# A change to a kernel

A Trainium2 kernel in raw Bass. Each change is traced through the code before it is run; then its result is given, and at the end why.

## The inputs

From the reference program:

~~~python
kernel_name = 'mk_hybrid_d1_jaxref_r8_18f616'
~~~

The reference program's inputs, by name, type and shape:

~~~text
L0_attn_a_x: float32 [16, 256, 128]
L0_attn_a_c_attn_w: float32 [384, 128]
L0_attn_a_c_attn_b: float32 [384]
L0_attn_a_q2l_w: float32 [32, 8]
L0_attn_a_q2l_b: float32 [32]
L0_attn_a_kv2l_w: float32 [32, 8]
L0_attn_a_kv2l_b: float32 [32]
L0_attn_a_l2o_w: float32 [8, 32]
L0_attn_a_l2o_b: float32 [8]
L0_attn_a_wqk_w: float32 [32, 32]
L0_attn_a_wqk_b: float32 [32]
L0_attn_a_cproj_w: float32 [128, 128]
L0_attn_a_cproj_b: float32 [128]
L0_attn_b_Wq: float32 [128, 128]
L0_attn_b_bq: float32 [128]
L0_attn_b_Wk: float32 [128, 128]
L0_attn_b_bk: float32 [128]
L0_attn_b_Wv: float32 [128, 128]
L0_attn_b_bv: float32 [128]
L0_attn_b_Wo: float32 [128, 128]
L0_attn_b_bo: float32 [128]
L0_ffn_gate_w: float32 [128, 8]
L0_ffn_gate_b: float32 [8]
L0_ffn_w1: float32 [8, 128, 512]
L0_ffn_b1: float32 [8, 512]
L0_ffn_w2: float32 [8, 512, 128]
L0_ffn_b2: float32 [8, 128]
~~~

## The kernel

This version passes the check below. Parts that the changes do not touch are left out, as marked.

~~~python
from contextlib import ExitStack
import itertools
import numpy as np
import concourse.bass as bass
from concourse import mybir
F32 = mybir.dt.float32
F32R = mybir.dt.float32r
BF16 = mybir.dt.bfloat16
F16 = mybir.dt.float16
I32 = mybir.dt.int32
ALU = mybir.AluOpType
ACT = mybir.ActivationFunctionType
AX = mybir.AxisListType.X
P = 128
B, S, D = 16, 256, 128
T = B * S
NT = T // P
H, HD, L = 16, 8, 32
G = 4
CH = 512
NCH = T // CH
CT = CH // P
UNITS = 8
E, F = 8, 512
FT = F // P
ROWS = 256
RB = ROWS // P
TILES = 2 * T // ROWS + E - 1
BLOCKS = TILES * RB
NH = NT // 2
# ... lines 31 to 38 left out
_COLS = {}
# ... lines 40 to 46 left out
CONST_W = _at
KEPT_W = _COLS["head_mask"][0]
# ... lines 49 to 76 left out
class Order:
    def __init__(self, eng, sem):
        self.eng, self.sem, self.base, self.n = eng, sem, 0, 0
    def did(self, ins):
        self.n += 1
        return ins.then_inc(self.sem, 1)
    def settle(self):
        self.eng.wait_ge(self.sem, self.n + self.base)
    def then(self, ins):
        self.did(ins)
        self.settle()
# ... lines 88 to 94 left out
    def __init__(self, kind, g, c, bank, by_act=("query", "key", "query2", "out_t", "gate_t")):
        self.kind, self.g, self.c, self.bank = kind, g, c, bank
# ... lines 97 to 103 left out
        s.before = last.get(s.bank)
# ... lines 105 to 109 left out
    return {(s.kind, s.g, s.c): s for s in steps}
def extras(units, bank, by_act):
# ... lines 112 to 118 stand in the diff
    def __init__(self):
        self.prologue = [Step(k, g, 0, bank) for k, g, bank in self.FIRST]
        self.project, self.second, self.close = [], [], []
        for unit in range(NCH * UNITS):
# ... lines 123 to 136 left out
def statistics_a(unit):
    c, u = divmod(unit, UNITS)
    if u == 2:
        return c + 2 if c + 2 < NCH else None
    if u == 6:
        return c - 1 if c else None
    return 1 if unit == 0 else None
# ... lines 144 to 152 left out
class Plan:
    FIRST = [("prep", 0, 7), ("query", 0, 6), ("key", 0, 5), ("query", 1, 7), ("key", 1, 6), ("value", 0, 4)]
# ... lines 155 to 162 left out
        self.prologue = [Step(k, g, 0, bank, self.BY_ACT) for k, g, bank in self.FIRST]
        self.early, self.late = [], []
        for unit in range(NCH * UNITS):
# ... lines 166 to 213 left out
def program(nc, x, c_attn_w, c_attn_b, q2l_w, q2l_b, kv2l_w, kv2l_b, l2o_w, l2o_b, wqk_w, wqk_b, cproj_w, cproj_b,
            Wq, bq, Wk, bk, Wv, bv, Wo, bo, gate_w, gate_b, w1, b1, w2, b2, const, out):
    x_tiles = x.rearrange("b s d -> (b s) d").rearrange("(t p) d -> p t d", p=P)
# ... lines 217 to 220 left out
    with ExitStack() as ctx:
        def sb(name, shape, dt=F32, scope=ctx):
            return scope.enter_context(nc.sbuf_tensor(name, shape, dt))
        def sem(name):
            return ctx.enter_context(nc.semaphore(name))
        X = sb("X", [P, NT, D])
        C = sb("C", [P, KEPT_W])
        ident = C[:, _COLS["ident"][0]:_COLS["ident"][1]]
        def con(name, rows=P):
            at, end = _COLS[name]
            return C[0:rows, at:end] if end <= KEPT_W else C_prep[0:rows, at - KEPT_W:end - KEPT_W]
        ident_b = sb("ident_b", [P, P], BF16)
        causal_b = sb("causal_b", [P, P], BF16)
        before_b = sb("before_b", [P, P], BF16)
# ... lines 235 to 237 left out
        gate = sb("gate", [P, E])
        gate_bias = sb("gate_bias", [P, E])
# ... lines 240 to 243 left out
        scratch1 = sb("scratch1", [1, 1])
        scratch2 = sb("scratch2", [1, 1])
# ... lines 246 to 250 left out
        sel_r = sb("sel_r", [P, P], F32R)
        layers = {}
        for name in "ab":
            layers[name] = dict(
                hi=[sb(f"{name}_proj{m}_hi", [P, H * L], F32R) for m in range(2)],
                lo=[sb(f"{name}_proj{m}_lo", [P, H * L], F32R) for m in range(2)],
                v_hi=sb(f"{name}_v_hi", [P, D], F32R), v_lo=sb(f"{name}_v_lo", [P, D], F32R),
                bias=sb(f"{name}_bias", [P, 2, G]), v_bias=sb(f"{name}_v_bias", [P, D]),
                out_w=sb(f"{name}_out_w", [P, D]), out_b=sb(f"{name}_out_b", [P, D]))
        minus_bias = sb("minus_bias", [P, 2, G])
        wqk_blk = sb("wqk_blk", [P, P])
        wqk_bias = sb("wqk_bias", [P, 1])
        b1_cols = sb("b1_cols", [P, E * FT])
        logit = sb("logit", [P, NT, E])
        slot_of = sb("slot_of", [P, 2 * NT], I32)
        lane_no = sb("lane_no", [P, P], F16)
        block_no = sb("block_no", [P, BLOCKS], F16)
        first_hot, second_hot = sb("first_hot", [P, NT, E]), sb("second_hot", [P, NT, E])
        chosen_b = sb("chosen_b", [P, NT, E], BF16)
        rest, work = sb("rest", [P, NH, E]), sb("work", [P, NH, E])
        top = [sb(f"top{k}", [P, NT]) for k in range(3)]
        gap, gap_exp, exp_sum = (sb(name, [P, NT]) for name in ("gap", "gap_exp", "exp_sum"))
        rank = sb("rank", [P, NH + 1, E])
        count = sb("count", [P, 2, E])
        count_i = sb("count_i", [P, 2, E], I32)
        tiles_of, tiles_to, tiles_from = (sb(name, [P, 3, E]) for name in ("tiles_of", "tiles_to", "tiles_from"))
        zeros = sb("zeros", [P, 3 * E])
        jump = sb("jump", [P, 8, E])
        slot_f = sb("slot_f", [P, 2, NT])
        block_i = sb("block_i", [P, 2, NT], I32)
        block_f = sb("block_f", [P, 2, NT])
        lane_f = sb("lane_f", [P, 2, NT])
        lane_hot = sb("lane_hot", [P, 2 * NH, P], F16)
        block_hot = sb("block_hot", [P, 2 * NH, BLOCKS], F16)
        table1 = sb("table1", [P, FIRST_BLOCKS])
        table2 = sb("table2", [P, 2, BLOCKS])
        source = sb("source", [P, BLOCKS], I32)
        emap_f = sb("emap_f", [1, TILES, 3 * E])
        emap_s = sb("emap_s", [1, 4, TILES])
        expert_of = sb("expert_of", [1, TILES], I32)
        weight = [sb(f"weight{k}", [P, NT]) for k in range(2)]
        got = sb("got", [P, 2 * CT, D])
        v_aug = sb("v_aug", [P, 2, CT, H, L])
        with ExitStack() as att:
            x_hi = sb("x_hi", [P, 2, CH], F32R, att)
            x_lo = sb("x_lo", [P, 2, CH], F32R, att)
            M = sb("M", [P, 2, P], F32, att)
            PT = sb("PT", [P, 2, 2, 3, 2, P], F32, att)
            o_t = sb("o_t", [P, 2, CH], F32, att)
            Y = sb("Y", [P, CT, D], F32, att)
            inv_sum = sb("inv_sum", [P, 2 * H], F32, att)
# ... lines 302 to 319 left out
        with ExitStack() as moe:
            xg = sb("xg", [P, 4, RB, D], F32, moe)
# ... lines 322 to 324 left out
            w1_lo = sb("w1_lo", [P, 2, F], F32R, moe)
            hid = sb("hid", [P, 2, FT, ROWS], F32, moe)
            b2_rows = sb("b2_rows", [P, E, D], F32, moe)
            y_rows = sb("y_rows", [P, 4, RB, D], F32, moe)
        with ExitStack() as prep:
            C_prep = sb("C_prep", [P, CONST_W - KEPT_W], F32, prep)
            cw = sb("cw", [P, 3, D], F32, prep)
            cp = sb("cp", [P, D], F32, prep)
            wb = sb("wb", [P, 4, D], F32, prep)
            wo_turned = sb("wo_turned", [P, D], F32, prep)
            cp_turned = sb("cp_turned", [P, D], F32, prep)
            q2l_t = sb("q2l_t", [HD, L], F32, prep)
            kv2l_t = sb("kv2l_t", [HD, L], F32, prep)
            kv2l_n = sb("kv2l_n", [L, HD], F32, prep)
            l2o_t = sb("l2o_t", [L, HD], F32, prep)
            wqk_t = sb("wqk_t", [L, L], F32, prep)
            b3 = sb("b3", [P, 3], F32, prep)
            lat_b = sb("lat_b", [L, 3], F32, prep)
            l2o_row = sb("l2o_row", [1, HD], F32, prep)
            rep = sb("rep", [P, 104], F32, prep)
            m_t = sb("m_t", [HD, HD], F32, prep)
            blk = [sb(f"blk{k}", [P, H, L], F32, prep) for k in range(2)]
            blk_v = sb("blk_v", [P, H, HD], F32, prep)
            blk_vb = sb("blk_vb", [P, H, HD], F32, prep)
            kvb_rep = sb("kvb_rep", [L, P], F32, prep)
            ones = sb("ones", [P, P], F32, prep)
# ... lines 351 to 362 stand in the diff
        constant_ready = sem("constant_ready")
        wo_ready = sem("wo_ready")
        pe_prep = sem("pe_prep")
        dve_prep = sem("dve_prep")
        dve_own = sem("dve_own")
        att_sems = {n: {k: sem(f"{n}_{k}") for k in (
            "w_ready", "freed_act", "freed_dve", "hi_ready", "queries_ready", "keys_ready", "s_ready", "max_ready", "mt_ready",
            "st_ready", "exp_done", "masked", "pv_ready", "o_copied", "ln_ready", "var_ready", "rstd_ready", "root_ready", "biased")} for n in "ab"}
        att_sems["a"].update({k: sem(f"a_{k}") for k in (
            "mt_copied", "queries_swapped", "keys_swapped", "straight_ready", "queries_roped", "keys_roped", "key_hi_ready", "query_hi_ready")})
        att_sems["b"].update({k: sem(f"b_{k}") for k in ("aug_ready", "queries_minus")})
        moe_sems = {n: {k: sem(f"m{n}_{k}") for k in (
# ... lines 375 to 377 left out
            *(f"got{k}" for k in range(2 * CT)), "got_used")} for n in "12"}
        kept = {n: [sem(f"kept{h}_{n}") for h in range(2)] for n in "ab"}
# ... lines 380 to 400 stand in the diff
                    sp.wait_ge(m["ln_ready"], nth)
                    sp.dma_start(normed_tiles[:, bass.ds(c * CT, CT), :], xn[:, :, :]).then_inc(kept[n][c // 4], 16)
                for c in range(NCH):
                    keep(c, gate_norm_b(c))
                sp.wait_ge(attended[n], 1)
                sp.dma_start(b2_rows[:, :, :].rearrange("p e d -> p (e d)"), b2.rearrange("e d -> (e d)").partition_broadcast(P)).then_inc(me["bias_ready"], 16)
                for i in range(TILES):
                    r = i % 4
                    sp.wait_ge(me["y_ready"], i + 1)
                    sp.dma_start(rows_out[bass.ds(i * ROWS, ROWS), :].rearrange("(b p) d -> p b d", p=P), y_rows[:, r, :, :]).then_inc(me[f"stored{r}"], 16)
            for c in range(NCH):
                sp.wait_ge(moe_sems["2"]["got_used"], 2 * CT * (c + 1))
# ... lines 413 to 415 left out
        def _(pool):
            nc.gpsimd.memset(neg_half[:, :], -0.5).then_inc(constant_ready, 1)
            pool.wait_ge(constant_ready, 1)
            def root(m, nth, which=0):
                pool.wait_ge(m["var_ready"], nth)
                nc.gpsimd.tensor_tensor(rstd[:, which, :], var_eps[:, which, :], neg_half[:, :], ALU.pow).then_inc(m["root_ready"], 1)
                pool.wait_ge(m["root_ready"], nth)
                nc.gpsimd.tensor_tensor(shift[:, which, :], neg_mean[:, which, :], rstd[:, which, :], ALU.mult).then_inc(m["rstd_ready"], 1)
# ... lines 424 to 431 left out
                nc.gpsimd.tensor_tensor(xs, xs, w["out_b"][:, :].unsqueeze(1).broadcast_to([P, CT, D]), ALU.add).then_inc(m["biased"], 1)
            def attention_a():
# ... lines 434 to 436 left out
                def start_rope(s):
                    which = 0 if s.kind == "query" else 1
                    pool.wait_ge(m["freed_act"], s.freed)
                    nc.gpsimd.tensor_tensor(two(straight[:, which, :]), two(whole[:, which, :]), con("cos").unsqueeze(1).broadcast_to([P, 2, S]),
                                            ALU.mult).then_inc(m["straight_ready"], 1)
                    turned[0] += 1
                def end_rope(s):
# ... lines 444 to 446 left out
                    dst = k_w[:, :] if which else q_rope[:, s.g % 2, :]
                    nc.gpsimd.tensor_tensor(dst, straight[:, which, :], swapped[:, which, :],
                                            ALU.add).then_inc(m["keys_roped" if which else "queries_roped"], 1)
# ... lines 450 to 456 stand in the diff
                        end_rope(s)
                        if (s.kind, s.g) == ("key", 0):
# ... lines 459 to 507 left out
            def experts(n):
# ... lines 509 to 527 left out
                        gather_results(n, *results_at(i))
                if n == "1":
# ... lines 530 to 537 stand in the diff
                nc.gpsimd.tensor_copy(turned_pairs(wo_turned[:, :], p2), pairs(wb[:, 3, :], p2)).then_inc(wo_ready, 1)
                nc.gpsimd.tensor_copy(turned_pairs(cp_turned[:, :], p2), pairs(cp[:, :], p2)).then_inc(wo_ready, 1)
# ... lines 540 to 546 left out
        def _(dve):
# ... lines 548 to 552 left out
            def end_statistics(m, which=0):
# ... lines 554 to 558 left out
                v.tensor_scalar(var_eps[:, which, :].unsqueeze(2), mv[:, which, :, 1:2], EPS, None, ALU.add).then_inc(m["var_ready"], 1)
            def statistics(m, c, which=0):
                tile_statistics(c, range(CT), which)
                end_statistics(m, which)
            own.then(v.memset(v_aug[:, :, :, :, :].rearrange("p a t h l -> p (a t h) l"), 0.0))
            for s2 in range(2):
                column = v_aug[:, :, :, :, 16 * s2 + HD:16 * s2 + HD + 1].rearrange("p a t (p2 s2 j) l -> p (a t) p2 s2 (j l)", p2=2, s2=2)
                for p2 in range(2):
                    own.did(v.memset(column[:, :, p2, s2, :], 1.0))
            own.did(v.memset(ones[:, :], 1.0))
            own.did(v.memset(ones_b[:, :], 1.0))
            own.did(v.memset(zeros[:, :], 0.0))
# ... lines 571 to 576 stand in the diff
            own.did(v.tensor_scalar(lat_b[:, 2:3], lat_b[:, 2:3], float(L) ** -0.5, None, ALU.mult))
            own.settle()
            v.memset(scratch1[:, :], 0.0).then_inc(dve_prep, 1)
            dve.wait_ge(pe_prep, 1)
            v.tensor_copy(m_t[:, :], bank[0][0:HD, 0:HD]).then_inc(dve_prep, 1)
            dve.wait_ge(pe_prep, 2)
            own.then(v.tensor_copy(rep[:, :], bank[1][:, 0:104]))
            mask_h = con("head_mask").unsqueeze(2).broadcast_to([P, H, L])
            for k, lo_ in ((0, 0), (1, L)):
                own.did(v.tensor_tensor(blk[k][:, :, :], rep[:, lo_:lo_ + L].unsqueeze(1).broadcast_to([P, H, L]), mask_h, ALU.mult))
            own.did(v.tensor_tensor(wqk_blk[:, :].rearrange("p (j l) -> p j l", j=G),
                                    rep[:, 2 * L:3 * L].unsqueeze(1).broadcast_to([P, G, L]),
                                    con("group_mask").unsqueeze(2).broadcast_to([P, G, L]), ALU.mult))
# ... lines 590 to 595 stand in the diff
            la, lb = layers["a"], layers["b"]
# ... lines 597 to 638 stand in the diff
                    dve.wait_ge(m["hi_ready"], s.c + 1)
                    v.tensor_tensor(x_lo[:, s.c % 2, :], at, x_hi[:, s.c % 2, :].bitcast(F32), ALU.subtract).then_inc(m["freed_dve"], 1)
                elif s.kind == "value":
                    dve.wait_ge(m["w_ready"], s.made)
                    heads = lambda ap: ap.rearrange("p (p2 s2 j d) -> p p2 s2 j d", p2=2, s2=2, j=G)
                    for p2 in range(2):
                        for s2 in range(2):
                            ins = v.tensor_tensor(
# ... lines 647 to 652 left out
                    v.scalar_tensor_tensor(qs[:, s.c % 2, s.g, :, :].rearrange("p b s -> p (b s)"), at, w["bias"][:, 0, s.g:s.g + 1],
                                           minus[:, 0, :].bitcast(F32), ALU.add, ALU.add).then_inc(m["freed_dve"], 1)
# ... lines 655 to 687 left out
            def pair_max(m, unit, pair):
                dve.wait_ge(m["s_ready"], 2 * unit + pair + 1)
                banks, cols = slice(2 - 2 * pair, 4 - 2 * pair), slice((2 - 2 * pair) * L, (4 - 2 * pair) * L, L)
# ... lines 691 to 791 left out
                own.then(v.tensor_tensor(emap_f[:, 0:EARLY, 0:E], con("block_no", 1)[:, 0:EARLY].unsqueeze(2).broadcast_to([1, EARLY, E]),
                                         tiles_to[0:1, full, :].unsqueeze(1).broadcast_to([1, EARLY, E]), ALU.is_ge))
# ... lines 794 to 799 left out
                own.then(v.tensor_tensor(emap_f[:, at, :], con("block_no", 1)[:, at].unsqueeze(2).broadcast_to([1, n, 3 * E]),
                                         every.unsqueeze(1).broadcast_to([1, n, 3 * E]), ALU.is_ge))
# ... lines 802 to 831 left out
            def close(m, w, plan, n):
# ... lines 833 to 844 left out
                v.memset(scratch1[:, :], 0.0).then_inc(attended[n], 1)
                dve.wait_ge(attended[n], 1)
            def attention_a():
                m, w, plan = att_sems["a"], layers["a"], PlanA()
                def swap(s):
                    which = 0 if s.kind == "query" else 1
                    dve.wait_ge(m["freed_act"], s.freed)
                    own.then(v.stream_shuffle(swapped[:, which, :], whole[:, which, :], [l + 1 - 2 * (l % 2) for l in range(L)]))
                    pair = swapped[:, which, :].rearrange("p (b s) -> p b s", b=2)
                    v.tensor_tensor(pair, pair, con("sin").unsqueeze(1).broadcast_to([P, 2, S]),
                                    ALU.mult).then_inc(m["keys_swapped" if which else "queries_swapped"], 1)
                def query_low(i):
# ... lines 857 to 871 stand in the diff
                        closing(m, w, plan.extra[unit - 1], True)
                    if unit + 1 < NCH * UNITS:
# ... lines 874 to 876 left out
                    if unit + 1 < NCH * UNITS:
                        pair_max(m, unit + 1, 1)
# ... lines 879 to 884 stand in the diff
                    if plan.project[unit]:
                        swap(plan.project[unit])
                    route_first(m, w, moe_sems["1"], plan, unit)
                close(m, w, plan, "a")
            def attention_b():
                m, w, plan = att_sems["b"], layers["b"], Plan()
                def join_max(unit):
                    c, u = divmod(unit, UNITS)
                    dve.wait_ge(m["mt_ready"], unit + 1)
                    v.tensor_tensor(q_aug[:, :, :], PS[:, 0:2, 3 * P:4 * P],
                                    qs[:, c % 2, u % G, u // G, :].bitcast(F32).rearrange("p (b q) -> p b q", b=2), ALU.add).then_inc(m["aug_ready"], 1)
# ... lines 896 to 1003 left out
            def add_expert_rows(n, c, rows, settle=True):
                m = moe_sems[n]
                for k in rows:
# ... lines 1007 to 1011 left out
                    ins = v.scalar_tensor_tensor(xs, got[:, k, :], weight[which][:, bass.ds(t, 1)], xs, ALU.mult, ALU.add)
# ... lines 1013 to 1023 left out
        def _(act):
# ... lines 1025 to 1050 left out
            def attention_a():
                m, w, plan = att_sems["a"], layers["a"], PlanA()
                def step(st):
# ... lines 1054 to 1060 left out
                    elif st.kind == "query2":
# ... lines 1062 to 1064 left out
                        s.activation(q_w[:, :], at, ACT.Identity, bias=wqk_bias[:, 0:1]).then_inc(m["freed_act"], 1)
# ... lines 1066 to 1073 left out
                    act.wait_ge(m["mt_ready"], unit + 1)
                    s.activation(max_t[:, :, :], PS[:, 0:2, 3 * P:4 * P], ACT.Copy).then_inc(m["mt_copied"], 1)
# ... lines 1076 to 1082 stand in the diff
                    copy_max(unit)
                    if plan.second[unit]:
# ... lines 1085 to 1144 left out
            def experts(n):
# ... lines 1146 to 1153 left out
                def gelu(i):
# ... lines 1155 to 1160 left out
                        act.wait_ge(m["down_ready"], i - 1)
                    for k in range(FT):
# ... lines 1163 to 1168 stand in the diff
                gelu(0)
                for i in range(TILES):
                    if i + 2 < TILES:
                        turned_high(i + 2)
                    if i + 1 < TILES:
                        gelu(i + 1)
# ... lines 1175 to 1187 stand in the diff
            attention_a()
            experts("1")
# ... lines 1190 to 1192 left out
        def _(pe):
            t_ = nc.tensor
            pe.wait_ge(dve_prep, 1)
            t_.matmul(bank[0][0:HD, 0:HD], kv2l_n[:, :], l2o_t[:, :], start=True, stop=True).then_inc(pe_prep, 1)
            pe.wait_ge(dve_prep, 2)
            for k, (lhs, rhs) in enumerate(((con("rep8", HD), q2l_t), (con("rep8", HD), kv2l_t), (con("rep32", L), wqk_t))):
                t_.matmul(bank[1][:, k * L:(k + 1) * L], lhs, rhs[:, :], start=True, stop=True)
            t_.matmul(bank[1][:, 3 * L:3 * L + HD], con("rep8", HD), m_t[:, :], start=True, stop=True).then_inc(pe_prep, 1)
            pe.wait_ge(dve_prep, 3)
            for k in range(2):
                t_.matmul(bank[k][:, :], cw[:, k, :], blk[k][:, :, :].rearrange("p h l -> p (h l)"), start=True, stop=True).then_inc(pe_prep, 1)
            t_.matmul(bank[4][:, 0:D], cw[:, 2, :], blk_v[:, :, :].rearrange("p h d -> p (h d)"), start=True, stop=True)
            t_.matmul(bank[4][:, D:2 * D], ones[:, :], blk_vb[:, :, :].rearrange("p h d -> p (h d)"), start=True, stop=False)
# ... lines 1206 to 1225 stand in the diff
                return t_.matmul(o, w_hi, x_lo, start=False, stop=True, skip_group_check=True)
            def bank_free(m, s):
                if s.before and s.before.by_act:
                    pe.wait_ge(m["freed_act"], s.before.freed)
                elif s.before:
                    pe.wait_ge(m["freed_dve"], s.before.freed)
# ... lines 1232 to 1243 left out
            def common(m, w, plan, s, nth, batches, moe):
# ... lines 1245 to 1249 left out
                elif s.kind == "value":
                    pe.wait_ge(m["freed_dve"], plan.find("prep", 0, s.c).freed)
                    for t in range(CT):
                        cols = slice(t * P, (t + 1) * P)
                        ins = product(at[:, cols], x_hi[:, s.c % 2, cols], x_lo[:, s.c % 2, cols], w["v_hi"][:, :], w["v_lo"][:, :])
                elif s.kind in ("query", "key"):
                    pe.wait_ge(m["freed_dve"], plan.find("prep", 0, s.c).freed)
                    cols, which = slice(s.g * P, (s.g + 1) * P), 0 if s.kind == "query" else 1
# ... lines 1258 to 1282 left out
            def causal(banks):
                for j in banks:
                    diagonal = bank[j].rearrange("p (a k) -> p a k", k=P)[:, 0:3:2, :]
                    t_.matmul(diagonal, ident_b[:, :], causal_b[:, :].unsqueeze(1).broadcast_to([P, 2, P]), start=True, stop=False,
                              skip_group_check=True)
# ... lines 1288 to 1302 left out
            def attention_a():
# ... lines 1304 to 1310 left out
                        common(m, w, plan, s, norm_b(s.c) if s.kind == "prep" else gate_norm_b(s.c), range(4), moe_sems["1"])
                def phase(unit, pair, next_unit):
                    turned, straight = [(2 * pair + h, 4 + h) for h in range(2)], [(2 - 2 * pair + h, 2 - 2 * pair + h) for h in range(2)]
                    rows = [slice(j * L, (j + 1) * L) for j in range(G)]
                    i, b_ = divmod(unit, 2)
                    i3 = i % 3
                    ni, nb = divmod(next_unit, 2) if next_unit < NCH * UNITS else (None, None)
                    if ni is not None and pair == 0:
                        pe.wait_ge(m["queries_ready"], ni + 1)
                        pe.wait_ge(m["keys_ready"], ni + 1)
                    if unit >= 0 and unit + pair:
                        pe.wait_ge(m["exp_done"], 2 * unit + pair)
                    for term, (q, k, kt, qt) in enumerate(((q_h, k_h, k_h, q_h), (q_l, k_h, k_l, q_h), (q_h, k_l, k_h, q_l))):
                        if ni is not None:
                            for j, at in straight:
                                t_.matmul(bank[at][:, P:3 * P], q[rows[j], ni % 3, nb, P:S], k[rows[j], ni % 3, nb, :], start=False, stop=False, skip_group_check=True)
                        if unit >= 0:
                            for j, at in turned:
                                t_.matmul(bank[at][:, P:3 * P], kt[rows[j], i3, b_, 0:P], qt[rows[j], i3, b_, :], start=(term == 0), stop=False, skip_group_check=True)
                        if ni is not None:
                            for j, at in straight:
                                ins = t_.matmul(bank[at][:, 0:P], q[rows[j], ni % 3, nb, 0:P], k[rows[j], ni % 3, nb, 0:P], start=False, stop=(term == 2), skip_group_check=True)
                            if term == 2:
                                ins.then_inc(m["s_ready"], 1)
                        if unit >= 0:
                            for j, at in turned:
                                t_.matmul(bank[at][:, 0:P], kt[rows[j], i3, b_, P:S], qt[rows[j], i3, b_, P:S], start=False, stop=False, skip_group_check=True)
                    if unit >= 0:
                        pe.wait_ge(m["mt_copied"], unit + 1)
                        for j, at in turned:
                            t_.matmul(bank[at][:, P:3 * P], sel_r[rows[j], :], max_t[rows[j], :, :].rearrange("p b q -> p (b q)"), start=False, stop=False, skip_group_check=True)
                        for j, at in turned:
                            ins = t_.matmul(bank[at][:, 0:P], sel_r[rows[j], :], max_t[rows[j], 1, :], start=False, stop=True, skip_group_check=True)
                        ins.then_inc(m["st_ready"], 1)
                def value_product(unit):
                    i, b_ = divmod(unit, 2)
# ... lines 1347 to 1360 stand in the diff
                    if unit + 1 < end:
                        causal((2, 3))
# ... lines 1363 to 1386 left out
                    common(m, w, plan, s, norm_b(s.c) if s.kind == "prep" else gate_norm_b(s.c), (0, 2, 1, 3), moe_sems["2"])
# ... lines 1388 to 1448 left out
            def experts(n):
# ... lines 1450 to 1458 left out
                def up(i):
# ... lines 1460 to 1464 left out
                    for k in range(FT):
                        cols = slice(k * P, (k + 1) * P)
# ... lines 1467 to 1533 left out
~~~

## The check

Each version is built for the chip and then run in the instruction-level simulator with its race detector on. The run must end, and the outputs must be finite and agree with the reference within bounds. A version can fail by a data race, a semaphore race, a deadlock, NaN or inf, wrong values, a read of memory that it has not written, or a refusal by the build. The simulator fills memory that was never written with NaN and refuses most reads of bytes that still belong to an earlier tile.

## Change 1, to the kernel above

~~~diff
--- before.py
+++ after.py
@@ -112,7 +112,7 @@
     return [Step({units[0]: "rank", units[1]: "table"}[unit], 0, 0, bank, by_act) if unit in units else None for unit in range(NCH * UNITS)]
 class PlanA:
     ROUTE = 44
-    FIRST = [("prep", 0, 7), ("query", 0, 6), ("key", 0, 5), ("value", 0, 4), ("query", 1, 7), ("key", 1, 6), ("query2", 0, 5)]
+    FIRST = [("prep", 0, 7), ("query", 0, 6), ("key", 0, 5), ("value", 0, 4), ("query", 1, 7), ("query2", 0, 5), ("key", 1, 6)]
     CLOSE = [("value", 0, 1), ("turn", 1, -1), ("gate_t", 0, -2), ("gate", 0, -2), ("out_t", 0, -1), ("out", 0, -1), ("prep", 0, 2), ("turn", 0, 0)]
     FIRST_CLOSE = [None, None, ("prep", 0, 1), None, ("value", 0, 1), None, ("prep", 0, 2), ("turn", 0, 0)]
     LAST = [("turn", 1, 0, 7), ("gate_t", 0, -1, 0), ("gate", 0, -1, 1), ("out_t", 0, 0, 2), ("out", 0, 0, 3), ("gate_t", 0, 0, 7), ("gate", 0, 0, 0)]
@@ -351,12 +351,18 @@
             pad = [sb(f"pad{k}", [P, H, L], F32, prep) for k in range(2)]
             bqk = sb("bqk", [HD, 2, H], F32, prep)
             bqk_all = sb("bqk_all", [P, 2, G, G], F32, prep)
+            bqk_turned = sb("bqk_turned", [P, 2 * H], F32, prep)
             bias_part = sb("bias_part", [P, 2], F32, prep)
         PS = ctx.enter_context(nc.psum_tensor("PS", [P, 8, 512], F32))
         bank = [PS[:, k, :] for k in range(8)]
         w_bank = bank[6:8]
         r_bank, h_bank, y_bank = bank[6:8], (bank[0:2], bank[2:4]), bank[4:6]
         first_loaded = sem("first_loaded")
+        weights_loaded = sem("weights_loaded")
+        const_loaded = sem("const_loaded")
+        x1_loaded = sem("x1_loaded")
+        x2_loaded = sem("x2_loaded")
+        b1_loaded = sem("b1_loaded")
         x0_loaded = sem("x0_loaded")
         rest_loaded = sem("rest_loaded")
         experts_loaded = sem("experts_loaded")
@@ -380,21 +386,27 @@
         attended = {n: sem(f"attended_{n}") for n in "ab"}
         stored = sem("stored")
         block = ctx.enter_context(nc.Block())
-        N_FIRST, N_REST = 13, 15
+        N_FIRST, N_WEIGHTS, N_REST = 9, 3, 12
         @block.sync
         def _(sp):
-            firsts = [(C_prep[:, :], const[:, KEPT_W:CONST_W]), (kv2l_n[:, :], kv2l_w), (l2o_t[:, :], l2o_w.rearrange("o l -> l o")),
-                      (q2l_t[:, :], q2l_w.rearrange("l d -> d l")), (kv2l_t[:, :], kv2l_w.rearrange("l d -> d l")),
-                      (wqk_t[:, :], wqk_w.rearrange("o l -> l o")),
-                      *((lat_b[:, k:k + 1], v.rearrange("(l a) -> l a", a=1)) for k, v in enumerate((q2l_b, kv2l_b, wqk_b))),
-                      (cw[:, :, :], c_attn_w.rearrange("(s p) c -> p s c", p=P)), (b3[:, :], c_attn_b.rearrange("(s p) -> p s", p=P)),
-                      (l2o_row[:, :], l2o_b.rearrange("(a o) -> a o", a=1)), (cp[:, :], cproj_w)]
-            assert len(firsts) == N_FIRST
+            small = [(kv2l_n[:, :], kv2l_w), (l2o_t[:, :], l2o_w.rearrange("o l -> l o")),
+                     (q2l_t[:, :], q2l_w.rearrange("l d -> d l")), (kv2l_t[:, :], kv2l_w.rearrange("l d -> d l")),
+                     (wqk_t[:, :], wqk_w.rearrange("o l -> l o")),
+                     *((lat_b[:, k:k + 1], v.rearrange("(l a) -> l a", a=1)) for k, v in enumerate((q2l_b, kv2l_b, wqk_b)))]
             with nc.allow_non_contiguous_dma(reason="small transposed weights"):
-                for dst, src in firsts:
+                for dst, src in small:
                     sp.dma_start(dst, src).then_inc(first_loaded, 16)
+                sp.dma_start(l2o_row[:, :], l2o_b.rearrange("(a o) -> a o", a=1)).then_inc(weights_loaded, 16)
+                sp.dma_start(b3[:, :], c_attn_b.rearrange("(s p) -> p s", p=P)).then_inc(weights_loaded, 16)
+            for dst, src in ((cp[:, :], cproj_w), (layers["a"]["out_b"][:, :], cproj_b.partition_broadcast(P)),
+                             (layers["b"]["out_b"][:, :], bo.partition_broadcast(P)), (layers["b"]["v_bias"][:, :], bv.partition_broadcast(P))):
+                sp.dma_start(dst, src).then_inc(rest_loaded, 16)
+            sp.dma_start(X[:, CT:2 * CT, :], x_tiles[:, CT:2 * CT, :]).then_inc(x1_loaded, 16)
+            sp.dma_start(X[:, 2 * CT:NT, :], x_tiles[:, 2 * CT:NT, :]).then_inc(x2_loaded, 16)
             sp.dma_start(W1[:, :].rearrange("p (e f) -> p e f", e=E), w1.rearrange("e d f -> d e f")).then_inc(experts_loaded, 16)
             sp.dma_start(W2[:, :].rearrange("p (e k d) -> p e k d", e=E, k=FT), w2.rearrange("e (k p) d -> p e k d", p=P)).then_inc(experts_loaded, 16)
+            with nc.allow_non_contiguous_dma(reason="biases as columns"):
+                sp.dma_start(b1_cols[:, :].rearrange("p (e k) -> p e k", e=E), b1.rearrange("e (k p) -> p e k", p=P)).then_inc(b1_loaded, 16)
             for n, e_ in (("a", "1"), ("b", "2")):
                 m, me = att_sems[n], moe_sems[e_]
                 def keep(c, nth):
@@ -450,7 +462,6 @@
                 def key_low(i):
                     pool.wait_ge(m["key_hi_ready"], i + 1)
                     nc.gpsimd.tensor_tensor(k_l[:, i % 3, :, :], two(k_w[:, :]), k_h[:, i % 3, :, :].bitcast(F32), ALU.subtract).then_inc(m["keys_ready"], 1)
-                root(m, 1)
                 for s in plan.prologue:
                     if s.kind in ("query", "key"):
                         start_rope(s)
@@ -530,8 +541,9 @@
                     root(att_sems["b"], 1)
                 for r in range(4):
                     pool.wait_ge(m[f"stored{r}"], 16 * len(range(r, TILES, 4)))
+            root(att_sems["a"], 1)
+            pool.wait_ge(const_loaded, 16)
             pool.wait_ge(rest_loaded, 16 * N_REST)
-            pool.wait_ge(first_loaded, 16 * N_FIRST)
             pairs = lambda ap, p2: ap.rearrange("p (a s j d) -> p a s j d", a=2, j=G, s=2)[:, p2, :, :, :]
             turned_pairs = lambda ap, p2: ap.rearrange("p (a j s d) -> p a s j d", a=2, j=G, s=2)[:, p2, :, :, :]
             for p2 in range(2):
@@ -571,6 +583,8 @@
             for k in range(2):
                 own.did(v.memset(pad[k][:, :, :], 0.0))
             own.settle()
+            dve.wait_ge(x0_loaded, 16)
+            statistics(att_sems["a"], 0)
             dve.wait_ge(first_loaded, 16 * N_FIRST)
             own.did(v.tensor_scalar(kvb_rep[:, :], ones[0:L, :], lat_b[:, 1:2], None, ALU.mult))
             own.did(v.tensor_scalar(wqk_t[:, :], wqk_t[:, :], float(L) ** -0.5, None, ALU.mult))
@@ -590,6 +604,7 @@
             own.did(v.tensor_tensor(blk_v[:, :, :], rep[:, 96:104].unsqueeze(1).broadcast_to([P, H, HD]),
                                     con("head_mask").unsqueeze(2).broadcast_to([P, H, HD]), ALU.mult))
             own.settle()
+            dve.wait_ge(weights_loaded, 16 * N_WEIGHTS)
             own.did(v.tensor_scalar(blk_vb[:, :, :], blk_v[:, :, :], b3[:, 2:3], None, ALU.mult))
             own.settle()
             v.memset(scratch1[:, :], 0.0).then_inc(dve_prep, 1)
@@ -597,42 +612,50 @@
             def halves(hi, lo_, src):
                 own.then(v.tensor_copy(hi, src))
                 own.did(v.tensor_tensor(lo_, src, hi.bitcast(F32), ALU.subtract))
-            dve.wait_ge(x0_loaded, 16)
-            statistics(att_sems["a"], 0)
             for k in range(2):
                 dve.wait_ge(pe_prep, 3 + k)
                 halves(la["hi"][k][:, :], la["lo"][k][:, :], bank[k][:, :])
             dve.wait_ge(pe_prep, 5)
             halves(la["v_hi"][:, :], la["v_lo"][:, :], bank[4][:, 0:D])
             own.did(v.tensor_copy(la["v_bias"][:, :], bank[4][:, D:2 * D]))
-            dve.wait_ge(rest_loaded, 16 * N_REST)
-            for dst, src in ((ident_b, "ident"), (causal_b, "causal"), (before_b, "before"), (sel_r, "sel"), (lane_no, "lane_no"), (block_no, "block_no")):
+            dve.wait_ge(const_loaded, 16)
+            for dst, src in ((ident_b, "ident"), (causal_b, "causal"), (sel_r, "sel")):
                 own.did(v.tensor_copy(dst[:, :], con(src)))
-            dve.wait_ge(pe_prep, 6)
-            own.did(v.tensor_copy(la["out_w"][:, :], bank[6][:, 0:D]))
-            own.did(v.tensor_copy(lb["out_w"][:, :], bank[6][:, D:2 * D]))
-            for copy in range(3):
-                cols = slice(copy * HD, (copy + 1) * HD)
-                own.did(v.tensor_scalar(pad[0][:, :, cols], bank[7][:, 0:D].rearrange("p (h d) -> p h d", h=H), float(HD) ** -0.5, None, ALU.mult))
-                own.did(v.tensor_copy(pad[1][:, :, cols], bank[7][:, D:2 * D].rearrange("p (h d) -> p h d", h=H)))
-            own.settle()
-            halves(lb["v_hi"][:, :], lb["v_lo"][:, :], bank[7][:, 2 * D:3 * D])
-            for k in range(2):
-                halves(lb["hi"][k][:, :], lb["lo"][k][:, :], pad[k][:, :, :].rearrange("p h l -> p (h l)"))
-            dve.wait_ge(pe_prep, 7)
-            own.then(v.tensor_copy(bias_part[:, :], bank[5][:, 2 * G:2 * G + 2]))
-            own.did(v.tensor_tensor(la["bias"][:, :, :], bank[5][:, 0:2 * G].rearrange("p (m g) -> p m g", m=2),
-                                    bias_part[:, :].unsqueeze(2).broadcast_to([P, 2, G]), ALU.add))
-            own.did(v.tensor_copy(wqk_bias[:, :], bank[5][:, 2 * G + 2:2 * G + 3]))
-            own.then(v.tensor_tensor(bqk_all[:, :, :, :].rearrange("p m g j -> p (m g) j"), bank[5][:, 32:32 + 2 * H].rearrange("p (m j) -> p m j", j=G),
-                                     con("group_mask").unsqueeze(1).broadcast_to([P, 2 * G, G]), ALU.mult))
-            own.then(v.tensor_reduce(lb["bias"][:, :, :], bqk_all[:, :, :, :], AX, ALU.add))
-            own.did(v.tensor_scalar(lb["bias"][:, 0, :], lb["bias"][:, 0, :], float(HD) ** -0.5, None, ALU.mult))
-            own.then(v.tensor_scalar(lb["bias"][:, 1, :], lb["bias"][:, 1, :], con("one24"), None, ALU.add))
-            for k in range(2):
-                own.did(v.tensor_scalar(minus_bias[:, k, :], lb["bias"][:, k, :], con("stack")[:, k:k + 1], None, ALU.mult))
-            own.settle()
-            v.memset(scratch1[:, :], 0.0).then_inc(dve_prep, 1)
+            own.then(v.memset(M[:, :, :], 0.0))
+            def columns_a():
+                dve.wait_ge(pe_prep, 6)
+                own.then(v.tensor_copy(bias_part[:, :], bank[5][:, 2 * G:2 * G + 2]))
+                own.did(v.tensor_tensor(la["bias"][:, :, :], bank[5][:, 0:2 * G].rearrange("p (m g) -> p m g", m=2),
+                                        bias_part[:, :].unsqueeze(2).broadcast_to([P, 2, G]), ALU.add))
+                own.did(v.tensor_copy(wqk_bias[:, :], bank[5][:, 2 * G + 2:2 * G + 3]))
+                own.settle()
+                v.memset(scratch1[:, :], 0.0).then_inc(dve_prep, 1)
+            def weights_b():
+                dve.wait_ge(rest_loaded, 16 * N_REST)
+                dve.wait_ge(pe_prep, 7)
+                own.did(v.tensor_copy(la["out_w"][:, :], bank[2][:, 0:D]))
+                own.did(v.tensor_copy(lb["out_w"][:, :], bank[2][:, D:2 * D]))
+                for copy in range(3):
+                    cols = slice(copy * HD, (copy + 1) * HD)
+                    own.did(v.tensor_scalar(pad[0][:, :, cols], bank[2][:, 2 * D:3 * D].rearrange("p (h d) -> p h d", h=H), float(HD) ** -0.5, None, ALU.mult))
+                    own.did(v.tensor_copy(pad[1][:, :, cols], bank[2][:, 3 * D:4 * D].rearrange("p (h d) -> p h d", h=H)))
+                own.did(v.tensor_copy(bqk_turned[:, :], bank[3][:, D:D + 2 * H]))
+                halves(lb["v_hi"][:, :], lb["v_lo"][:, :], bank[3][:, 0:D])
+                own.settle()
+                v.memset(scratch2[:, :], 0.0).then_inc(dve_prep, 1)
+            def halves_b():
+                for k in range(2):
+                    halves(lb["hi"][k][:, :], lb["lo"][k][:, :], pad[k][:, :, :].rearrange("p h l -> p (h l)"))
+                own.then(v.tensor_tensor(bqk_all[:, :, :, :].rearrange("p m g j -> p (m g) j"), bqk_turned[:, :].rearrange("p (m j) -> p m j", j=G),
+                                         con("group_mask").unsqueeze(1).broadcast_to([P, 2 * G, G]), ALU.mult))
+                own.then(v.tensor_reduce(lb["bias"][:, :, :], bqk_all[:, :, :, :], AX, ALU.add))
+                own.did(v.tensor_scalar(lb["bias"][:, 0, :], lb["bias"][:, 0, :], float(HD) ** -0.5, None, ALU.mult))
+                own.then(v.tensor_scalar(lb["bias"][:, 1, :], lb["bias"][:, 1, :], con("one24"), None, ALU.add))
+                for k in range(2):
+                    own.did(v.tensor_scalar(minus_bias[:, k, :], lb["bias"][:, k, :], con("stack")[:, k:k + 1], None, ALU.mult))
+                for dst, src in ((before_b, "before"), (lane_no, "lane_no"), (block_no, "block_no")):
+                    own.did(v.tensor_copy(dst[:, :], con(src)))
+                own.settle()
             def closing(m, w, s, pairs_first):
                 at = bank[s.bank]
                 if s.kind == "prep":
@@ -857,15 +880,19 @@
                     dve.wait_ge(m["query_hi_ready"], i + 1)
                     v.tensor_tensor(q_l[:, i % 3, :, :].rearrange("p b s -> p (b s)"), q_w[:, :],
                                     q_h[:, i % 3, :, :].rearrange("p b s -> p (b s)").bitcast(F32), ALU.subtract).then_inc(m["queries_ready"], 1)
-                own.then(v.memset(M[:, :, :], 0.0))
-                for s in plan.prologue:
-                    if s.kind in ("query", "key"):
-                        swap(s)
-                    elif s.kind in ("prep", "value"):
-                        closing(m, w, s, True)
+                prep_, query0, key0, value0, query1, _, key1 = plan.prologue
+                closing(m, w, prep_, True)
+                columns_a()
+                weights_b()
+                swap(query0)
+                swap(key0)
+                closing(m, w, value0, True)
                 query_low(0)
+                swap(query1)
                 pair_max(m, 0, 0)
                 pair_max(m, 0, 1)
+                swap(key1)
+                halves_b()
                 for unit in range(NCH * UNITS):
                     c, u = divmod(unit, UNITS)
                     if unit and plan.extra[unit - 1]:
@@ -879,6 +906,10 @@
                     if plan.close[unit]:
                         closing(m, w, plan.close[unit], True)
                     if statistics_a(unit) is not None:
+                        if statistics_a(unit) == 1 and unit == 0:
+                            dve.wait_ge(x1_loaded, 16)
+                        if statistics_a(unit) == 2 and c == 0:
+                            dve.wait_ge(x2_loaded, 16)
                         if statistics_a(unit) < c:
                             dve.wait_ge(m["freed_dve"], plan.find("out", 0, c - 1).freed)
                         statistics(m, statistics_a(unit))
@@ -1076,7 +1107,7 @@
                 normal("a", 0, 1, 0)
                 for st in plan.prologue:
                     step(st)
-                    if (st.kind, st.g) == ("key", 0):
+                    if st.kind == "query2":
                         key_high(0)
                 for unit in range(NCH * UNITS):
                     c, u = divmod(unit, UNITS)
@@ -1163,6 +1194,7 @@
                         ins = s.activation(hid[:, r % 2, k, :], h_bank[r % 2][k // 2][:, k % 2 * ROWS:(k % 2 + 1) * ROWS], ACT.Gelu,
                                            bias=b1_cols[:, bass.ds(e * FT + k, 1)])
                     ins.then_inc(m["gelu_ready"], 1)
+                act.wait_ge(b1_loaded, 16)
                 act.wait_ge(m["slots_ready"], 1)
                 turned_high(0)
                 turned_high(1)
@@ -1175,13 +1207,13 @@
                     if n == "1" and i == TILES - 3:
                         normal("b", 0, 1, 0)
             act.dma_start(X[:, 0:CT, :], x_tiles[:, 0:CT, :]).then_inc(x0_loaded, 16)
-            rest = [(C[:, :], const[:, 0:KEPT_W]), *((wb[:, k, :], w) for k, w in enumerate((Wq, Wk, Wv, Wo))),
+            act.dma_start(C_prep[:, :], const[:, KEPT_W:CONST_W]).then_inc(first_loaded, 16)
+            act.dma_start(cw[:, :, :], c_attn_w.rearrange("(s p) c -> p s c", p=P)).then_inc(weights_loaded, 16)
+            act.dma_start(C[:, :], const[:, 0:KEPT_W]).then_inc(const_loaded, 16)
+            rest = [*((wb[:, k, :], w) for k, w in enumerate((Wq, Wk, Wv, Wo))),
                     *((bqk[:, k, :], v.rearrange("(h d) -> d h", d=HD)) for k, v in enumerate((bq, bk))),
-                    (layers["a"]["out_b"][:, :], cproj_b.partition_broadcast(P)), (layers["b"]["out_b"][:, :], bo.partition_broadcast(P)),
-                    (layers["b"]["v_bias"][:, :], bv.partition_broadcast(P)), (gate_bias[:, :], gate_b.partition_broadcast(P)),
-                    (gate[:, :], gate_w), (X[:, CT:2 * CT, :], x_tiles[:, CT:2 * CT, :]), (X[:, 2 * CT:NT, :], x_tiles[:, 2 * CT:NT, :]),
-                    (b1_cols[:, :].rearrange("p (e k) -> p e k", e=E), b1.rearrange("e (k p) -> p e k", p=P))]
-            assert len(rest) == N_REST
+                    (gate_bias[:, :], gate_b.partition_broadcast(P)), (gate[:, :], gate_w)]
+            assert len(rest) + 4 == N_REST
             with nc.allow_non_contiguous_dma(reason="biases as columns"):
                 for dst, src in rest:
                     act.dma_start(dst, src).then_inc(rest_loaded, 16)
@@ -1206,20 +1238,21 @@
             t_.matmul(bank[4][:, D:2 * D], kvb_rep[:, :], l2o_t[:, :].unsqueeze(1).broadcast_to([L, H, HD]), start=False, stop=False)
             ins = t_.matmul(bank[4][:, D:2 * D], ones[0:1, :], l2o_row[:, :].unsqueeze(1).broadcast_to([1, H, HD]), start=False, stop=True)
             ins.then_inc(pe_prep, 1)
-            pe.wait_ge(rest_loaded, 16 * N_REST)
-            pe.wait_ge(wo_ready, 4)
-            for dst, src in ((bank[6][:, 0:D], cp_turned[:, :]), (bank[6][:, D:2 * D], wo_turned[:, :]), (bank[7][:, 0:D], wb[:, 0, :]),
-                             (bank[7][:, D:2 * D], wb[:, 1, :]), (bank[7][:, 2 * D:3 * D], wb[:, 2, :])):
-                ins = t_.transpose(dst, src, ident)
-            ins.then_inc(pe_prep, 1)
             for k in range(2):
                 for g in range(G):
                     t_.matmul(bank[5][:, k * G + g:k * G + g + 1], blk[k][:, g * G:(g + 1) * G, :].rearrange("p h l -> p (h l)"), b3[:, k:k + 1],
                               start=True, stop=True)
+            pe.wait_ge(const_loaded, 16)
             for k in range(3):
-                t_.matmul(bank[5][:, 2 * G + k:2 * G + k + 1], con("rep32", L), lat_b[:, k:k + 1], start=True, stop=True)
-            t_.matmul(bank[5][:, 32:32 + 2 * H], con("stack8", HD), bqk[:, :, :].rearrange("p m h -> p (m h)"), start=True, stop=True).then_inc(pe_prep, 1)
-            pe.wait_ge(dve_prep, 4)
+                ins = t_.matmul(bank[5][:, 2 * G + k:2 * G + k + 1], con("rep32", L), lat_b[:, k:k + 1], start=True, stop=True)
+            ins.then_inc(pe_prep, 1)
+            def turn_weights_b():
+                pe.wait_ge(rest_loaded, 16 * N_REST)
+                pe.wait_ge(wo_ready, 4)
+                for dst, src in ((bank[2][:, 0:D], cp_turned[:, :]), (bank[2][:, D:2 * D], wo_turned[:, :]), (bank[2][:, 2 * D:3 * D], wb[:, 0, :]),
+                                 (bank[2][:, 3 * D:4 * D], wb[:, 1, :]), (bank[3][:, 0:D], wb[:, 2, :])):
+                    t_.transpose(dst, src, ident)
+                t_.matmul(bank[3][:, D:D + 2 * H], con("stack8", HD), bqk[:, :, :].rearrange("p m h -> p (m h)"), start=True, stop=True).then_inc(pe_prep, 1)
             def product(o, w_hi, w_lo, x_hi, x_lo, start=True):
                 t_.matmul(o, w_hi, x_hi, start=start, stop=False, skip_group_check=True)
                 t_.matmul(o, w_lo, x_hi, start=False, stop=False, skip_group_check=True)
@@ -1347,14 +1380,18 @@
                     weighted(m, unit, i % G, b_, b_ * S)
                 for s in plan.prologue:
                     step(s)
+                    if s.kind == "prep":
+                        turn_weights_b()
+                        pe.wait_ge(dve_prep, 4)
+                pe.wait_ge(dve_prep, 5)
+                causal(range(4))
+                phase(-1, 0, 0)
+                phase(-1, 1, 0)
                 for s in plan.prologue[-4:]:
                     if s.by_act:
                         pe.wait_ge(m["freed_act"], s.freed)
                     else:
                         pe.wait_ge(m["freed_dve"], s.freed)
-                causal(range(4))
-                phase(-1, 0, 0)
-                phase(-1, 1, 0)
                 end = NCH * UNITS
                 for unit in range(end):
                     turn_max(m, unit)
~~~

### Trace

1. Hunks in order.
   - `FIRST`: query2 (bank 5) now precedes key1 (bank 6).
   - New `bqk_turned` in scope `prep`; five new load semaphores; counts become 9, 3, 12.
   - SP loads are split over `first_loaded`, `weights_loaded`, `rest_loaded`, `x1_loaded`, `x2_loaded`, `b1_loaded`.
   - Pool: `root` moves ahead of the weight turning, and the `first_loaded` wait becomes `const_loaded`.
   - DVE: statistics move earlier; the `M` memset moves ahead of the end of preparation; the rest becomes `columns_a`, `weights_b`, `halves_b`, called inside the prologue.
   - ACT: `key_high(0)` follows query2; a `b1_loaded` wait is added; loads are re-sorted.
   - PE: bias matmuls (bank 5) come before `turn_weights_b` (banks 2 and 3), which now runs after the prep step; the freed waits follow the first scores.

2. Load counts. `first_loaded`: 5 + 3 small loads on SP plus `C_prep` on ACT = 9. `weights_loaded`: `l2o_row`, `b3`, `cw` = 3. `rest_loaded`: 4 on SP, then 4 `wb`, 2 `bqk`, gate bias and gate = 12, and the assert holds. Each wait asks for the full 16 * N, so increments from two queues cannot meet it partially. `cw` and `b3` are covered for PE: DVE waits `weights_loaded` before the increment that makes `dve_prep` 3, and PE waits for 3.

3. Preparation counts. `pe_prep` goes 1, 2, 3, 4, 5, then 6 after the `lat_b` matmuls and 7 after the `stack8` matmul. `columns_a` waits 6 and `weights_b` waits 7. `dve_prep` goes 1, 2 (`m_t`), 3, then 4 in `columns_a` and 5 in `weights_b`. The numbers agree.

4. Do PE and DVE wait on each other? DVE needs `closing(prep_)`, so ACT's `hi_ready`, so PE's prep step. PE reaches that step after `pe_prep` 6 without waiting for `dve_prep` 4. `root` needs `var_ready`, now produced before `first_loaded` is awaited. PE then issues the turned weights and waits for 4, which follows `closing(prep_)`. `weights_b` finds 7 already coming. No cycle appears here. `query_low(0)` needs query2, which precedes key1 on PE and does not need `swap(query1)` by any printed line. The ACT step bodies are partly left out.

5. PSUM. Banks 0 and 1 are read by `halves` for layer a, and those reads are settled before `dve_prep` 4. Banks 2 and 3 are read in `weights_b`, settled before 5. `causal(range(4))` follows `pe.wait_ge(dve_prep, 5)`. For unit -1, `straight` gives banks 2, 3 and then 0, 1, never 4 to 7, so moving the freed waits below them exposes none of banks 4 to 7. Bank 5 is read by `columns_a` before 4, and key0 comes after 4. Bank 7 now has only the prep step. The banks are in order.

6. SBUF scopes. `with ExitStack() as att:` holds `x_hi`, `x_lo`, `M`, `PT`; that block ends before `with ExitStack() as moe:`, which ends before `with ExitStack() as prep:`. All three sit at the same indentation. A tensor is released on leaving its context, so `prep` buffers start where `att` buffers start. The passing code fits this: `v_aug`, memset early, is in the outer scope, while `M` was first memset in `attention_a`, after every DVE preparation. PE's old `pe.wait_ge(dve_prep, 4)` stood before any attention step. Is this overlay still respected?

7. Offsets from the common base, in bytes per partition. `att`: `x_hi` 2*512*4 = 4096, at 0 to 4096; `x_lo` at 4096 to 8192; `M` 1024, at 8192 to 9216; then `PT`. `prep`: `C_prep` at 0, then `cw` 1536, `cp` 512, `wb` 2048, `wo_turned` 512, `cp_turned` 512, small tensors, `blk` 2*2048. The width of `C_prep` is unprinted, but it holds `rep8`, `rep32`, `head_mask` and `group_mask`: the earlier program read these with only `first_loaded` awaited. Two 128-wide matrices plus 16 + 4 columns make at least 1104 bytes. `wb` then starts at 3152 or later. With a `C_prep` near 1.1 to 2 KB, `wb` crosses 4096, and `x_lo` for c = 0 covers 4096 to 6144.

8. First trip. PE runs step prep and increments its semaphore. ACT writes `x_hi[:, 0, :]`, bytes 0 to 2048, on top of the start of `C_prep`. DVE then does `v.tensor_tensor(x_lo[:, s.c % 2, :], ...)`. Meanwhile PE goes on to `turn_weights_b`, reading `wb[:, 0, :]` to `wb[:, 2, :]` and `con("stack8", HD)`. What orders the DVE and ACT writes with those PE reads? PE only waits `rest_loaded` and `wo_ready`, and the writers wait only for the prep product. `pe_prep` 7 is awaited in `weights_b`, after `closing`. Nothing orders them.

9. The loads have the same trouble: `wb` and `bqk` arrive under `rest_loaded`, while DVE reaches `closing(m, w, prep_, True)` having waited only for `const_loaded`, `weights_loaded` and `x0_loaded`. A DMA write into `wb` and the `x_lo` write to the same bytes are unordered. Formerly `dve.wait_ge(rest_loaded, ...)` came first.

10. `own.then(v.memset(M[:, :, :], 0.0))` runs before `columns_a` waits `pe_prep` 6. PE's bias matmuls read `blk[k]`, issued after `pe_prep` 5. With a `C_prep` near 1.5 KB, `blk[0]` lies around 7.6 to 9.7 KB, over `M` at 8192. DVE has waited only for 5, so this is another unordered pair.

11. Later, `halves_b` reads `con("group_mask")`, `pad` and `bqk_turned` after `x_hi`, `x_lo`, and the rope buffers have been written. `group_mask` is in `C_prep`, under `x_hi`. The bytes would therefore also be spoiled for layer b, apart from any race.

12. Weighing. Semaphore totals, banks and wait chains close. The overlay of `prep` on `att` does not: the change begins attention writes while preparation buffers are still loading or being read. Wrong layer b weights, or a refused read, would follow, but the unordered accesses of steps 8 to 10 come earlier and the detector sees them first. The remaining doubt is lines 302 to 319, which could alter the placement. The forecast is a data race in SBUF.

Verdict before the run: it fails with a data race (chance of passing: 12 in 100).

### Result

The version failed with a data race.

~~~text
RaceCondition: Single-core race (core 0)
WRITE(M) without proper synchronization with prior op WRITE(cp_turned) which is Pool instruction #10, but this WRITE is only synchronized with Pool instructions through #4.
Prior Instruction I-291 :  PL TensorCopy out=[dt.float32@cp_turned_set:[[128, 128], [8, 2], [16, 4], [1, 8]]] in=[dt.float32@cp_set:[[128, 128], [1, 64]]]  update:S[wo_ready]++1
Current Instruction I-2532 : DVE Memset out=[dt.float32@M_set:[[256, 128], [1, 256]]] mode=Const constant=0  update:S[dve_own]++1
~~~

## Trying a fix

Steps 6 to 10 found this overlay. Here DVE's `M` memset, I-2532, meets Pool's write of `cp_turned`, I-291, Pool #10, while synchronized only through Pool #4. Repair: give `prep` bytes first reused by routing and experts, since a wait would undo the early start.

~~~diff
--- before.py
+++ after.py
@@ -281,4 +281,31 @@
         block_f = sb("block_f", [P, 2, NT])
         lane_f = sb("lane_f", [P, 2, NT])
+        with ExitStack() as prep:
+            C_prep = sb("C_prep", [P, CONST_W - KEPT_W], F32, prep)
+            cw = sb("cw", [P, 3, D], F32, prep)
+            cp = sb("cp", [P, D], F32, prep)
+            wb = sb("wb", [P, 4, D], F32, prep)
+            wo_turned = sb("wo_turned", [P, D], F32, prep)
+            cp_turned = sb("cp_turned", [P, D], F32, prep)
+            q2l_t = sb("q2l_t", [HD, L], F32, prep)
+            kv2l_t = sb("kv2l_t", [HD, L], F32, prep)
+            kv2l_n = sb("kv2l_n", [L, HD], F32, prep)
+            l2o_t = sb("l2o_t", [L, HD], F32, prep)
+            wqk_t = sb("wqk_t", [L, L], F32, prep)
+            b3 = sb("b3", [P, 3], F32, prep)
+            lat_b = sb("lat_b", [L, 3], F32, prep)
+            l2o_row = sb("l2o_row", [1, HD], F32, prep)
+            rep = sb("rep", [P, 104], F32, prep)
+            m_t = sb("m_t", [HD, HD], F32, prep)
+            blk = [sb(f"blk{k}", [P, H, L], F32, prep) for k in range(2)]
+            blk_v = sb("blk_v", [P, H, HD], F32, prep)
+            blk_vb = sb("blk_vb", [P, H, HD], F32, prep)
+            kvb_rep = sb("kvb_rep", [L, P], F32, prep)
+            ones = sb("ones", [P, P], F32, prep)
+            pad = [sb(f"pad{k}", [P, H, L], F32, prep) for k in range(2)]
+            bqk = sb("bqk", [HD, 2, H], F32, prep)
+            bqk_all = sb("bqk_all", [P, 2, G, G], F32, prep)
+            bqk_turned = sb("bqk_turned", [P, 2 * H], F32, prep)
+            bias_part = sb("bias_part", [P, 2], F32, prep)
         lane_hot = sb("lane_hot", [P, 2 * NH, P], F16)
         block_hot = sb("block_hot", [P, 2 * NH, BLOCKS], F16)
@@ -327,31 +354,4 @@
             b2_rows = sb("b2_rows", [P, E, D], F32, moe)
             y_rows = sb("y_rows", [P, 4, RB, D], F32, moe)
-        with ExitStack() as prep:
-            C_prep = sb("C_prep", [P, CONST_W - KEPT_W], F32, prep)
-            cw = sb("cw", [P, 3, D], F32, prep)
-            cp = sb("cp", [P, D], F32, prep)
-            wb = sb("wb", [P, 4, D], F32, prep)
-            wo_turned = sb("wo_turned", [P, D], F32, prep)
-            cp_turned = sb("cp_turned", [P, D], F32, prep)
-            q2l_t = sb("q2l_t", [HD, L], F32, prep)
-            kv2l_t = sb("kv2l_t", [HD, L], F32, prep)
-            kv2l_n = sb("kv2l_n", [L, HD], F32, prep)
-            l2o_t = sb("l2o_t", [L, HD], F32, prep)
-            wqk_t = sb("wqk_t", [L, L], F32, prep)
-            b3 = sb("b3", [P, 3], F32, prep)
-            lat_b = sb("lat_b", [L, 3], F32, prep)
-            l2o_row = sb("l2o_row", [1, HD], F32, prep)
-            rep = sb("rep", [P, 104], F32, prep)
-            m_t = sb("m_t", [HD, HD], F32, prep)
-            blk = [sb(f"blk{k}", [P, H, L], F32, prep) for k in range(2)]
-            blk_v = sb("blk_v", [P, H, HD], F32, prep)
-            blk_vb = sb("blk_vb", [P, H, HD], F32, prep)
-            kvb_rep = sb("kvb_rep", [L, P], F32, prep)
-            ones = sb("ones", [P, P], F32, prep)
-            pad = [sb(f"pad{k}", [P, H, L], F32, prep) for k in range(2)]
-            bqk = sb("bqk", [HD, 2, H], F32, prep)
-            bqk_all = sb("bqk_all", [P, 2, G, G], F32, prep)
-            bqk_turned = sb("bqk_turned", [P, 2 * H], F32, prep)
-            bias_part = sb("bias_part", [P, 2], F32, prep)
         PS = ctx.enter_context(nc.psum_tensor("PS", [P, 8, 512], F32))
         bank = [PS[:, k, :] for k in range(8)]
~~~

The `M`/`cp_turned` overlap bounds `C_prep` below 4608 bytes, so `prep` needs at most about 21.3 KB. From `lane_hot` through `got` there are 22,996 bytes even without `table1`, so `v_aug` and all `att` buffers stay clear and no space is added. Those tensors are likely first written after `halves_b`. A left-out early write to them, a clash over `scratch2`, or an order fault in the prologue that this race hid could still fail it. Chance of passing: 77 in 100.

The patched version passed the check.

The run confirms that the patched version is free of the race on `M` and of any other fault the check sees; it was not run on a chip. The patch cures the fault with no added wait and keeps all of change 1. It gives up only the old sharing with `att` and `moe`: `prep` now shares bytes with `lane_hot` to `got`. That nothing writes those before `halves_b` was a guess at left-out lines. The run shows only that no write there races with a use of `prep` or spoils the outputs.

## Why change 1 failed

The rule is from the Trainium skill's architecture page: the engines run independently, and unsynchronized access by two of them to the same memory is a hazard. Tensors of two closed scopes that start at one base can lie on the same bytes, whatever their names.

In the passing kernel the memset stood in `attention_a`, after DVE had waited for `pe_prep` 6. PE gave that only after `pe.wait_ge(wo_ready, 4)`, so Pool's turning was covered. Change 1 puts the memset after the wait for `pe_prep` 5, and PE gives 5 without waiting for `wo_ready`.

A chip would be harmed too: either write may land last and spoil the turned weights or the zeros of `M`.

The trace in hindsight. Step 6 decided it, and steps 8 to 10 drew the race. Step 10 picked the right write, `M`, but the wrong partner.

- Step 5, "Bank 7 now has only the prep step", is false: `("query", 1, 7)` uses it too.
- Step 7 supposes a `C_prep` "near 1.1 to 2 KB", which does not hold: the overlap of `M` with `cp_turned` needs `C_prep` above 3072 and below 4608 bytes. `wb` therefore starts above 5120 and does not cross 4096.
- Step 9, "having waited only for `const_loaded`, `weights_loaded` and `x0_loaded`", is false: DVE has also waited for `first_loaded` and for `pe_prep`. None of these covers `rest_loaded`.
- Step 10 supposes a `C_prep` "near 1.5 KB", which does not hold either: `blk[0]` starts at `C_prep` + 6072 or later, above 9144. It meets `M`, which ends at 9216, only if `C_prep` is below 3144 bytes.

Steps 8, 9 and 11 rest on the unprinted width and column places of `C_prep`; their pairs were not run alone. The pairs of `x_lo` with `wb` in steps 8 and 9 need `C_prep` below 4096 bytes, since `x_lo` for c = 0 ends at 6144 and `wb` starts at `C_prep` + 2048. The result settles the doubt over lines 302 to 319. The patched version has none of these overlays, since `att` starts after the bytes of `prep`.

To carry over. When a write or a setup step is moved earlier or later, look for tensors of another closed scope on the same bytes, and check that every engine still using them is awaited, Pool included.
